# Tail of the software pipeline: where the last two tiles' transposed probabilities live in PSUM, and the scratch output of the variance pass

A Trainium2 kernel in raw Bass, reviewed for correctness before it was run.

## The reference

~~~python
import numpy as np
import jax
import jax.numpy as jnp
def _softmax(x, axis=-1):
    return jax.nn.softmax(x, axis=axis)
def _gelu(x):
    return jax.nn.gelu(x, approximate=True)
def _silu(x):
    return jax.nn.silu(x)
def _sigmoid(x):
    return jax.nn.sigmoid(x)
def _layernorm(x, axis=-1, eps=1e-05):
    m = jnp.mean(x, axis=axis, keepdims=True)
    v = jnp.var(x, axis=axis, keepdims=True)
    return (x - m) / jnp.sqrt(v + eps)
def _scatter_add(tgt, idx, src, axis=0):
    return tgt.at[idx].add(src)
def _segment_sum(src, seg, n):
    return jax.ops.segment_sum(src, seg, n)
kernel_name = 'mk_flamingo_gated_d1_seqx_r2_99710b'
def setup_inputs(seed: int=0):
    np.random.seed(seed)
    _w = jnp.asarray
    def _rec_inputs():
        import jax
        import jax.numpy as jnp
        _rk = jax.random.key(seed)
        x = -0.000125 + 0.9999 * jax.random.normal(jax.random.fold_in(_rk, 1), (4, 2048, 512), jnp.float32)
        _lenS = 2048 - jax.random.randint(jax.random.fold_in(_rk, 7), (4,), 0, max(1, 2048 // 4) + 1, jnp.int32)
        _lenS2 = 77 - jax.random.randint(jax.random.fold_in(_rk, 8), (4,), 0, max(1, 77 // 4) + 1, jnp.int32)
        _ctx_1024P = jax.random.normal(jax.random.fold_in(_rk, 11), (4, 16, 512), jnp.float32)
        _ctx_1024c = jax.random.dirichlet(jax.random.fold_in(_rk, 511), 0.3 * jnp.ones((16,), jnp.float32), (4, 77))
        _ctx_1024t = jnp.einsum('bsk,bkd->bsd', _ctx_1024c, _ctx_1024P)
        _ctx_1024t = _ctx_1024t * jax.lax.rsqrt(jnp.mean(jnp.square(_ctx_1024t)) + 1e-12) * 0.953939
        ctx_1024 = 4.13588e-05 + 0.999923 * (_ctx_1024t + 0.3 * jax.random.normal(jax.random.fold_in(_rk, 611), (4, 77, 512), jnp.float32))
        _g = jax.random.normal(jax.random.fold_in(_rk, 9001), (2, 1), jnp.float32)
        _g = jnp.sign(_g) * jnp.maximum(jnp.abs(_g), 1.0) + (_g == 0) * 1.0
        g_xattn = _g[0]
        g_ffn = _g[1]
        return (x, ctx_1024, g_xattn, g_ffn)
    x, ctx_1024, g_xattn, g_ffn = _rec_inputs()
    def _L0_xattn_setup():
        import jax, jax.numpy as jnp
        import numpy as np
        key = jax.random.key(seed)
        k1, k2 = jax.random.split(key)
        hidden_states = jax.random.normal(k1, (8, 2048, 512), dtype=jnp.float32)
        visual_hidden_state = jax.random.normal(k2, (8, 512, 512), dtype=jnp.float32)
        return {'hidden_states': hidden_states, 'visual_hidden_state': visual_hidden_state}
    _L0_xattn_all = _L0_xattn_setup()
    _L0_xattn_in = {k: v for k, v in _L0_xattn_all.items() if k in ()}
    del _L0_xattn_all
    def _L0_ffn_setup():
        import jax, jax.numpy as jnp
        import numpy as np
        ALPHA = 1.0
        key = jax.random.key(seed)
        ks = jax.random.split(key, 7)
        B, S, IN, OUT = (8, 4096, 512, 512)
        RANK, DDIM, UDIM = (4, 100, 50)
        return {'hidden_states': jax.random.normal(ks[0], (B, S, IN), dtype=jnp.float32), 'W': jax.random.normal(ks[1], (OUT, IN), dtype=jnp.float32) * 0.02, 'b': jax.random.normal(ks[2], (OUT,), dtype=jnp.float32) * 0.02, 'lora_down': jax.random.normal(ks[3], (RANK, DDIM), dtype=jnp.float32) * 0.1, 'lora_up': jax.random.normal(ks[4], (UDIM, RANK), dtype=jnp.float32) * 0.1, 'down_aux': jax.random.normal(ks[5], (DDIM, IN), dtype=jnp.float32) * 0.03, 'up_aux': jax.random.normal(ks[6], (OUT, UDIM), dtype=jnp.float32) * 0.03}
    _L0_ffn_all = _L0_ffn_setup()
    _L0_ffn_in = {k: v for k, v in _L0_ffn_all.items() if k in ('W', 'b', 'lora_down', 'lora_up', 'down_aux', 'up_aux')}
    del _L0_ffn_all
    return {'x': x, 'ctx_1024': ctx_1024, 'g_xattn': g_xattn, 'g_ffn': g_ffn, 'L0_ffn_W': _L0_ffn_in['W'], 'L0_ffn_b': _L0_ffn_in['b'], 'L0_ffn_lora_down': _L0_ffn_in['lora_down'], 'L0_ffn_lora_up': _L0_ffn_in['lora_up'], 'L0_ffn_down_aux': _L0_ffn_in['down_aux'], 'L0_ffn_up_aux': _L0_ffn_in['up_aux']}
def reference(x, ctx_1024, g_xattn, g_ffn, L0_ffn_W, L0_ffn_b, L0_ffn_lora_down, L0_ffn_lora_up, L0_ffn_down_aux, L0_ffn_up_aux):
    import jax
    import jax.numpy as jnp
    def _L0_xattn_ref(hidden_states, visual_hidden_state):
        import jax, jax.numpy as jnp
        import numpy as np
        fusion_scores = jnp.einsum('bsd,bvd->bsv', hidden_states, visual_hidden_state)
        fusion_probs = jax.nn.softmax(fusion_scores, axis=-1)
        fusion_output = jnp.einsum('bsv,bvd->bsd', fusion_probs, visual_hidden_state)
        return fusion_output
    def _L0_ffn_ref(hidden_states, W, b, lora_down, lora_up, down_aux, up_aux):
        import jax, jax.numpy as jnp
        import numpy as np
        ALPHA = 1.0
        lilora_weight = up_aux @ (lora_up @ (lora_down @ down_aux))
        base = jnp.einsum('bsi,oi->bso', hidden_states, W) + b
        delta = jnp.einsum('bsi,oi->bso', hidden_states, lilora_weight)
        return base + ALPHA * delta
    x = x + jnp.tanh(g_xattn[0]) * _L0_xattn_ref(_layernorm(x, axis=-1), ctx_1024)
    x = x + jnp.tanh(g_ffn[0]) * _L0_ffn_ref(_layernorm(x, axis=-1), L0_ffn_W, L0_ffn_b, L0_ffn_lora_down, L0_ffn_lora_up, L0_ffn_down_aux, L0_ffn_up_aux)
    return x
_drawn_inputs = setup_inputs
def setup_inputs(seed=0):
    import zlib
    import numpy as np
    out = dict(_drawn_inputs(seed))
    spreads = {}
    factors = {'L0_ffn_b': 4.324,
     'L0_ffn_lora_down': 3.111,
     'L0_ffn_lora_up': 3.38,
     'L0_ffn_down_aux': 3.202,
     'L0_ffn_up_aux': 3.347}
    for name, (base, spread) in spreads.items():
        noise = np.random.default_rng([zlib.crc32(name.encode()), seed]).standard_normal(out[name].shape)
        drawn = base * np.exp(spread * noise) if base else spread * noise
        out[name] = jnp.asarray(drawn.astype(out[name].dtype))
    for name, factor in factors.items():
        out[name] = (out[name] * factor).astype(out[name].dtype)
    return out
~~~

## The kernel before

This version failed with a data race:

~~~text
PsumBankConflict: PSUM bank conflict (core 0): Activation READ(y_ps) and the earlier PE WRITE(y_ps) both use PSUM bank 4, partitions 0-31, and nothing orders them: the earlier instruction is PE instruction #2045 and engine Activation is only synchronized with PE instructions through #2033. Two engines may not access one 2048-byte PSUM bank within the same 32-partition quadrant at the same time, reads included and whether or not their bytes overlap (here partitions 0-127 on PE and 0-95 on Activation): the bank is one single-ported RAM per partition and the hardware does not arbitrate. On trn2 the NEFF runs to completion and NRT reports TRAINIUM_NC_ERROR_TYPE_PSUM_COLLISION (NRT_EXEC_COMPLETED_WITH_ERR, code 1004), a colliding read can return corrupted data and a colliding Activation or DVE write is mostly dropped; measured for every pairing of a PE write, an Activation read or write and a DVE read or write in one block, clean across quadrants and across banks. Order the two with a semaphore wait, or put them on different banks. (neuron-cc's scheduler fences such pairs, in a pass concourse does not run; Tile serializes the accesses to each PSUM bank.)
Prior Instruction I-4243 :  PE Matmult out=[dt.float32@y_ps_set+2048:[[3072, 128], [1, 256]]] in=[dt.float32r@wc_set+3540:[[4720, 128], [1, 256]], dt.float32r@xT_set+2944:[[4096, 128], [1, 128]]] start_tensor_calc=False stop_tensor_calc=True tile_size=(128, 128) tile_position=(0, 0)  update:S[x_done]++1
[cut]
~~~

~~~python
from contextlib import ExitStack
import concourse.bass as bass
from concourse import mybir
F32 = mybir.dt.float32
F32R = mybir.dt.float32r
ALU = mybir.AluOpType
ACT = mybir.ActivationFunctionType
AX = mybir.AxisListType
P = 128
EPS = 1e-5
XRING = 8
UNIT = 2
ORING = 4
TRING = 4
YRING = 3
def build_kernel(nc, x, xt_in, ctx_in, W, b_gates, low_in, low_out, out):
    B, S, D = x.shape
    V = ctx_in.shape[1]
    LR = low_in.shape[1] - D
    U = low_out.shape[0]
    LQ = 32
    KC = D // P
    TB = S // P
    T = B * TB
    HB = XRING
    STATS, ROWS, CENTRE, TURN, PRODUCT, TAKE, SWITCH = HB, HB + 1, HB + 2, HB + 3, HB + 4, HB + 5, 2 * HB - 1
    H = D // 2
    VP = V + 1
    Q = P // 2
    R = V - Q
    K0 = 96 + R
    DMAS = 5
    assert TB == 2 * HB and V + R <= 96 and D == 512
    x_units = x.rearrange("b (u p n) d -> (b u) p n d", p=P, n=UNIT)
    out_units = out.rearrange("b (u p n) d -> (b u) p n d", p=P, n=UNIT)
    with ExitStack() as stack:
        def sb(name, shape, dt=F32):
            return stack.enter_context(nc.sbuf_tensor(name, shape, dt))
        def ps(name, shape, dt=F32):
            return stack.enter_context(nc.psum_tensor(name, shape, dt))
        def sem(name):
            return stack.enter_context(nc.semaphore(name))
        ident = sb("ident", [P, P])
        b_row = sb("b_row", [P, D + 2])
        tg = sb("tg", [P, 2])
        half_neg = sb("half_neg", [P, 2])
        eps = sb("eps", [P, 2])
        bias_g = sb("bias_g", [P, D])
        low_in_sb = sb("low_in_sb", [low_in.shape[0], LR + D])
        low_out_sb = sb("low_out_sb", [U, LR + D])
        up_st = sb("up_st", [LR, D], F32R)
        dn_st = sb("dn_st", [LR, D], F32R)
        dn_bn = sb("dn_bn", [LR, 6])
        dn_mv = sb("dn_mv", [LR, 2])
        w_rows = sb("w_rows", [P, KC, D])
        w_cent = sb("w_cent", [P, KC, D])
        w_bn = sb("w_bn", [P, 2, 6])
        w_mv = sb("w_mv", [P, 2, 2])
        w_nmean = sb("w_nmean", [P, 2])
        wc = sb("wc", [P, KC, 2, D + VP], F32R)
        c_rows = sb("c_rows", [V, D])
        c_bn = sb("c_bn", [V, 6])
        c_mv = sb("c_mv", [V, 2])
        c_cent = sb("c_cent", [V, D])
        ct = sb("ct", [P, 2, KC, V], F32R)
        v_hi = sb("v_hi", [V, 2 * D], F32R)
        v_lo = sb("v_lo", [V, 2 * D], F32R)
        stacks = sb("stacks", [P, 2, 2, 2 * D], F32R)
        x_sb = sb("x_sb", [P, XRING, D])
        xt_raw = sb("xt_raw", [P, XRING // UNIT, UNIT, KC, P])
        xT = sb("xT", [P, TRING, 2, KC, P], F32R)
        bn = sb("bn", [P, 2, 6])
        stat = sb("stat", [P, 4, 3])
        stat_eps = sb("stat_eps", [P, 4, 2])
        rs = sb("rs", [P, 4, 2])
        s_max = sb("s_max", [P, 2])
        neg_max = sb("neg_max", [P, 2])
        expd = sb("expd", [P, 2, Q + V])
        e_sum = sb("e_sum", [P, 2])
        e_inv = sb("e_inv", [P, 2])
        p_ext = sb("p_ext", [P, 2, 2 * V])
        pT = sb("pT", [P, 2, 2, P], F32R)
        x1 = sb("x1", [P, 2, D])
        x1_sum = sb("x1_sum", [P, 2])
        x1_nmean = sb("x1_nmean", [P, 2])
        squares = sb("squares", [P, D])
        x1_bias = sb("x1_bias", [P, 4, D])
        o_sb = sb("o_sb", [P, ORING, D])
        y_ps = ps("y_ps", [P, YRING, 2, D])
        a_ps = ps("a_ps", [P, D])
        c_ps = ps("c_ps", [P, D])
        ct_ps = c_ps[:, 0:KC * V].rearrange("p (c v) -> p c v", c=KC)
        def y_half(k, h):
            return y_ps[:, k % YRING, h, :]
        def y_both(k):
            return y_ps[:, k % YRING, :, 0:H]
        def scores(k):
            return y_half(k, 1)[:, H:H + V]
        def p_transposed(k):
            return y_half(k, 0)[:, H:H + P]
        def twice(k):
            e = expd[:, k % 2, 0:1]
            return bass.AP(tensor=e.tensor, offset=e.offset, ap=[e.ap[0], [Q, 2], [1, V]])
        def cw_ps(n):
            return a_ps[0:V, :] if n == 0 else c_ps[0:V, :]
        def w_bank(c):
            return y_ps[:, 1 + c // 2, c % 2, :]
        ld_x = [sem(f"ld_x{i}") for i in range(XRING // UNIT)]
        st_o = [sem(f"st_o{i}") for i in range(ORING // UNIT)]
        ld_w = [sem(f"ld_w{i}") for i in range(2)]
        ld_b, ld_gates, ld_in, ld_out, ld_ctx = (sem(n) for n in ("ld_b", "ld_gates", "ld_in", "ld_out", "ld_ctx"))
        zeroed, ident_ok, tg_ok, biasg_ok = (sem(n) for n in ("zeroed", "ident_ok", "tg_ok", "biasg_ok"))
        low_mm, dn_own, dn_ok, up_hi_ok, up_ok = (sem(n) for n in ("low_mm", "dn_own", "dn_ok", "up_hi_ok", "up_ok"))
        w_centred = [sem(f"w_centred{i}") for i in range(2)]
        w_own, w_nmean_ok, w_tr, w_hi_ok, w_lo_ok = (sem(n) for n in ("w_own", "w_nmean_ok", "w_tr", "w_hi_ok", "w_lo_ok"))
        c_own, c_centred, c_tr, ct_hi_ok, ct_lo_ok = (sem(n) for n in ("c_own", "c_centred", "c_tr", "ct_hi_ok", "ct_lo_ok"))
        c_cols, cw_mm, v_hi_ok, v_lo_ok = (sem(n) for n in ("c_cols", "cw_mm", "v_hi_ok", "v_lo_ok"))
        stacked = [sem(f"stacked{i}") for i in range(2)]
        ld_xt = [sem(f"ld_xt{i}") for i in range(XRING // UNIT)]
        xh_ready, xl_ready, x_done = (sem(n) for n in ("xh_ready", "xl_ready", "x_done"))
        bn_ok, mv_ready, rs_own, rs_ready = (sem(n) for n in ("bn_ok", "mv_ready", "rs_own", "rs_ready"))
        max_own, nmax_ready, exp_done, inv_ready, p_ready = (
            sem(n) for n in ("max_own", "nmax_ready", "exp_done", "inv_ready", "p_ready"))
        expd_ok = sem("expd_ok")
        s_ready, pt_ready, pT_hi, pT_lo, a_ready, y_ready = (
            sem(n) for n in ("s_ready", "pt_ready", "pT_hi", "pT_lo", "a_ready", "y_ready"))
        last_x1b_ready = sem("last_x1b_ready")
        x1_ready, nmean_ready, var1_ready, x1b_ready, out_ready = (
            sem(n) for n in ("x1_ready", "nmean_ready", "var1_ready", "x1b_ready", "out_ready"))
        def all_tiles(step, prep, until=T + 1):
            for t in range(until):
                step(t, t)
                if t % TB >= HB and t < T - TB:
                    prep(t // TB + 1, t % TB)
        def switches(t, k):
            return t % TB == k and t < T - TB
        def real(t):
            return 0 <= t < T
        def first(t, n):
            return t < n
        def x_landed(eng, t, k):
            eng.wait_ge(ld_x[k % XRING // UNIT], 16 * (unit_turn(t, k, XRING) + 1))
        def xt_landed(eng, t, k):
            eng.wait_ge(ld_xt[k % XRING // UNIT], 16 * (unit_turn(t, k, XRING) + 1))
        def unit_turn(t, k, ring):
            return t // ring
        block = stack.enter_context(nc.Block())
        def load_w(eng, half):
            eng.dma_start(w_rows[:, 2 * half:2 * half + 2, :],
                          W.rearrange("(c p) d -> p c d", p=P)[:, 2 * half:2 * half + 2, :]).then_inc(ld_w[half], 16)
        @block.sync
        def _(sp):
            def load_x(u, slot):
                sp.dma_start(x_sb[:, UNIT * slot:UNIT * slot + UNIT, :],
                             x_units[u:u + 1].rearrange("o p n d -> p (o n) d")).then_inc(ld_x[slot], 16)
            def load_xt(u, slot):
                sp.dma_start(xt_raw[:, slot:slot + 1, :, :, :].rearrange("p o n c r -> p (o n c r)"),
                             xt_in[u:u + 1].rearrange("o p e -> p (o e)")).then_inc(ld_xt[slot], 16)
            def load_ctx(n):
                sp.dma_start(c_rows[:, :], ctx_in[n:n + 1].rearrange("o v d -> (o v) d")).then_inc(ld_ctx, 16)
            def stack_rows(n, part):
                if n == 0:
                    sp.wait_ge(zeroed, 1)
                else:
                    sp.wait_ge(y_ready, TB * n - (HB if part == 0 else 0))
                sp.wait_ge(v_hi_ok, 2 * n + 2)
                hi, lo, to = v_hi[:, :].bitcast(F32), v_lo[:, :].bitcast(F32), stacks[:, part, :, :].bitcast(F32)
                for rows, source in ((to[0:V, 0, :], hi), (to[96:K0, 0, :], hi[Q:V, :]), (to[0:Q, 1, :], hi[0:Q, :])):
                    sp.dma_start(rows, source).then_inc(stacked[part], 16)
                sp.wait_ge(v_lo_ok, 2 * n + 2)
                for rows, source in ((to[V:V + R, 0, :], lo[Q:V, :]), (to[Q:P, 1, :], lo[0:Q, :])):
                    sp.dma_start(rows, source).then_inc(stacked[part], 16)
            def unit(u):
                o, i, later = u % (ORING // UNIT), u % (XRING // UNIT), u + XRING // UNIT
                sp.wait_ge(out_ready, UNIT * u + UNIT)
                sp.dma_start(out_units[u].rearrange("p n d -> p (n d)"),
                             o_sb[:, UNIT * o:UNIT * o + UNIT, :].rearrange("p n d -> p (n d)")).then_inc(st_o[o], 16)
                if later < T // UNIT:
                    load_x(later, i)
                    sp.wait_ge(xl_ready, UNIT * u + UNIT)
                    load_xt(later, i)
            sp.dma_start(low_in_sb[:, :], low_in).then_inc(ld_in, 16)
            sp.dma_start(low_out_sb[:, :], low_out).then_inc(ld_out, 16)
            load_w(sp, 1)
            load_xt(0, 0)
            load_x(0, 0)
            for u in range(1, XRING // UNIT):
                load_xt(u, u)
                load_x(u, u)
            for part in range(2):
                stack_rows(0, part)
            NU = TB // UNIT
            for u in range(B * NU - 1):
                n, k = u // NU, u % NU
                if n < B - 1:
                    if k == 1:
                        sp.wait_ge(v_lo_ok, 2 * n + 2)
                        load_ctx(n + 1)
                    if k >= NU - 2:
                        stack_rows(n + 1, k - (NU - 2))
                unit(u)
            for n in range(UNIT):
                t = T - UNIT + n
                sp.wait_ge(out_ready, t + 1)
                sp.dma_start(out_units[T // UNIT - 1][:, n, :], o_sb[:, t % ORING, :]).then_inc(st_o[-1], 16)
            for i, s in enumerate(st_o):
                sp.wait_ge(s, 16 * (T // ORING) + (16 * (UNIT - 1) if i == len(st_o) - 1 else 0))
        @block.gpsimd
        def _(pool):
            pool.memset(ident[:, :], 0.0).then_inc(ident_ok, 1)
            pool.memset(half_neg[:, :], -0.5).then_inc(ident_ok, 1)
            pool.memset(eps[:, :], EPS).then_inc(ident_ok, 1)
            pool.wait_ge(ident_ok, 3)
            pool.affine_select(out=ident[:, :], in_=ident[:, :], compare_op=ALU.not_equal, fill=1.0,
                               base=0, pattern=[[-1, P]], channel_multiplier=1).then_inc(ident_ok, 1)
            pool.memset(stacks[:, :, 0, :].bitcast(F32), 0.0).then_inc(zeroed, 1)
            pool.memset(wc[:, :, :, D + V:D + VP].bitcast(F32), 0.0).then_inc(zeroed, 1)
            def x_lo(t, k):
                pool.wait_ge(xh_ready, t + 1)
                pool.tensor_tensor(xT[:, k % TRING, 1, :, :], xt_raw[:, k % XRING // UNIT, k % UNIT, :, :],
                                   xT[:, k % TRING, 0, :, :].bitcast(F32), ALU.subtract).then_inc(xl_ready, 1)
            def step(t, k):
                if real(t - 1) and real(t):
                    j, q = (k - 1) % 2, (k - 1) % 4
                    if first(t - 1, 1):
                        pool.wait_ge(biasg_ok, 1)
                    pool.wait_ge(x1_ready, t)
                    if not first(t, 5):
                        pool.wait_ge(out_ready, t - 4)
                    pool.tensor_tensor(x1_bias[:, q, :], x1[:, j, :], bias_g[:, :], ALU.add).then_inc(x1b_ready, 1)
                if not real(t):
                    if real(t + 2):
                        x_lo(t + 2, k + 2)
                q, a, b = (k + 2) % 4, 0 if real(t + 2) else 1, 2 if real(t - 1) else 1
                if real(t - 1):
                    pool.wait_ge(var1_ready, t)
                if real(t + 2):
                    pool.wait_ge(mv_ready, t + 3)
                pool.tensor_tensor(stat_eps[:, q, a:b], stat[:, q, 1 + a:1 + b], eps[:, a:b], ALU.add).then_inc(rs_own, 1)
                pool.wait_ge(rs_own, t + 3)
                pool.tensor_tensor(rs[:, q, a:b], stat_eps[:, q, a:b], half_neg[:, a:b], ALU.pow).then_inc(rs_ready, 1)
                if real(t) and real(t + 2):
                    x_lo(t + 2, k + 2)
            def prep(n, k):
                pass
            for k in (-2, -1):
                step(k, k)
            all_tiles(step, prep)
        @block.scalar
        def _(act):
            load_w(act, 0)
            act.dma_start(c_rows[:, :], ctx_in[0]).then_inc(ld_ctx, 16)
            act.dma_start(b_row[:, D:D + 2], b_gates[D:D + 2].partition_broadcast(P)).then_inc(ld_gates, 16)
            act.dma_start(b_row[:, 0:D], b_gates[0:D].partition_broadcast(P)).then_inc(ld_b, 16)
            def ctx_rows_hi(n):
                act.wait_ge(ld_ctx, 16 * n + 16)
                if n == 0:
                    act.wait_ge(tg_ok, 1)
                else:
                    for s in stacked:
                        act.wait_ge(s, 16 * DMAS * n)
                act.activation(v_hi[:, 0:D], c_rows[:, :], ACT.Copy, scale=tg[0:V, 0:1]).then_inc(v_hi_ok, 1)
            def ctx_product_hi(n):
                act.wait_ge(cw_mm, n + 1)
                act.activation(v_hi[:, D:2 * D], cw_ps(n), ACT.Copy, scale=tg[0:V, 0:1]).then_inc(v_hi_ok, 1)
            def prep(n, k):
                if k == TURN:
                    act.wait_ge(c_tr, n + 1)
                    act.activation(ct[:, 0, :, :], ct_ps, ACT.Copy).then_inc(ct_hi_ok, 1)
            def ctx_columns(n):
                if n == 0:
                    act.wait_ge(zeroed, 2)
                else:
                    act.wait_ge(s_ready, TB * n)
                act.wait_ge(ct_lo_ok, n + 1)
                for part in range(2):
                    act.activation(wc[:, :, part, D:D + V], ct[:, part, :, :].bitcast(F32), ACT.Copy).then_inc(c_cols, 1)
            def x_hi(t, k):
                xt_landed(act, t, k)
                if not first(t, TRING):
                    act.wait_ge(x_done, t - TRING + 1)
                act.activation(xT[:, k % TRING, 0, :, :], xt_raw[:, k % XRING // UNIT, k % UNIT, :, :], ACT.Copy)\
                    .then_inc(xh_ready, 1)
            def p_hi(t, k):
                act.wait_ge(pt_ready, t + 1)
                act.activation(pT[0:96, k % 2, 0, :], p_transposed(k)[0:96, :], ACT.Copy).then_inc(pT_hi, 1)
                act.activation(pT[Q:P, k % 2, 1, :], p_transposed(k)[0:Q, :], ACT.Copy).then_inc(pT_hi, 1)
            def exponents(t, k):
                j = k % 2
                act.wait_ge(nmax_ready, t + 1)
                if first(t, 1):
                    act.wait_ge(expd_ok, 1)
                act.activation(expd[:, j, 0:V], scores(k), ACT.Exp, bias=neg_max[:, j:j + 1],
                               scale=rs[:, k % 4, 0:1], accum_out=e_sum[:, j:j + 1]).then_inc(exp_done, 1)
            def probabilities(t, k):
                j = k % 2
                act.wait_ge(inv_ready, t + 1)
                act.activation(p_ext[:, j, :].rearrange("p (a v) -> p a v", a=2), twice(k), ACT.Copy,
                               scale=e_inv[:, j:j + 1]).then_inc(p_ready, 1)
            def variance(t, k):
                s = (k + 3) % 4
                act.wait_ge(nmean_ready, t + 1)
                act.activation(squares[:, :], x1[:, k % 2, :], ACT.Square, bias=x1_nmean[:, k % 2:k % 2 + 1],
                               scale=D ** -0.5, accum_out=stat[:, s, 2:3]).then_inc(var1_ready, 1)
            def step(t, k):
                if real(t - 1):
                    p_hi(t - 1, k - 1)
                if t == T:
                    variance(t - 2, k - 2)
                if switches(t, SWITCH):
                    ctx_columns(t // TB + 1)
                if real(t):
                    exponents(t, k)
                if real(t + 2):
                    x_hi(t + 2, k + 2)
                if real(t):
                    probabilities(t, k)
                if real(t - 1) and t != T - 1:
                    variance(t - 1, k - 1)
                if switches(t, STATS):
                    ctx_rows_hi(t // TB + 1)
                if switches(t, TAKE):
                    ctx_product_hi(t // TB + 1)
            act.wait_ge(ld_gates, 16)
            act.activation(tg[:, :], b_row[:, D:D + 2], ACT.Tanh).then_inc(tg_ok, 1)
            act.wait_ge(ld_w[1], 16)
            for i in range(2):
                act.activation(w_cent[:, 2 + i, :], w_rows[:, 2 + i, :], ACT.Copy, scale=-1.0 / D,
                               accum_out=w_nmean[:, i:i + 1]).then_inc(w_nmean_ok, 1)
            act.wait_ge(low_mm, 2)
            act.activation(up_st[:, :], c_ps[0:LR, :], ACT.Copy).then_inc(up_hi_ok, 1)
            for i in range(2):
                act.wait_ge(w_nmean_ok, i + 1)
                act.activation(w_cent[:, 2 + i, :], w_rows[:, 2 + i, :], ACT.Identity, bias=w_nmean[:, i:i + 1])\
                    .then_inc(w_centred[1], 1)
            for k in (0, 1):
                x_hi(k, k)
            act.wait_ge(tg_ok, 1)
            for c in range(KC):
                act.wait_ge(w_tr, c + 1)
                act.activation(wc[:, c, 0, 0:D], w_bank(c), ACT.Copy, scale=tg[:, 1:2]).then_inc(w_hi_ok, 1)
                if c == 0:
                    prep(0, TURN)
            ctx_rows_hi(0)
            ctx_columns(0)
            ctx_product_hi(0)
            act.wait_ge(ld_b, 16)
            act.activation(bias_g[:, :], b_row[:, 0:D], ACT.Copy, scale=tg[:, 1:2]).then_inc(biasg_ok, 1)
            all_tiles(step, prep)
        @block.tensor
        def _(pe):
            pe.wait_ge(ld_in, 16)
            pe.matmul(a_ps[0:LR, :], low_in_sb[:, 0:LR], low_in_sb[:, LR:LR + D], start=True, stop=True)\
                .then_inc(low_mm, 1)
            pe.wait_ge(ld_out, 16)
            pe.matmul(c_ps[0:LR, :], low_out_sb[:, 0:LR], low_out_sb[:, LR:LR + D], start=True, stop=True)\
                .then_inc(low_mm, 1)
            def prep(n, k):
                if k == TURN:
                    pe.wait_ge(c_centred, n + 1)
                    if n == 0:
                        pe.wait_ge(up_ok, 1)
                    else:
                        pe.wait_ge(v_lo_ok, 2 * n)
                    for c in range(KC):
                        mm = pe.transpose(ct_ps[:, c, :], c_cent[:, c * P:(c + 1) * P], ident[0:V, 0:V])
                    mm.then_inc(c_tr, 1)
                if k == PRODUCT:
                    pe.wait_ge(ct_hi_ok, n + 1)
                    if n:
                        pe.wait_ge(ct_lo_ok, n + 1)
                    m = 0
                    for c in range(KC):
                        for lhs, rhs in ((0, 0), (0, 1), (1, 0)):
                            if n == 0 and lhs == 1 and c == 0:
                                pe.wait_ge(ct_lo_ok, 1)
                            if n == 0 and lhs == 0:
                                pe.wait_ge(w_lo_ok if rhs else w_hi_ok, c + 1)
                            mm = pe.matmul(cw_ps(n), ct[:, lhs, c, :], wc[:, c, rhs, 0:D],
                                           start=(m == 0), stop=(m == 3 * KC - 1))
                            m += 1
                    mm.then_inc(cw_mm, 1)
            def x_product(t, k, h, chunks):
                n = H if h == 0 else H + VP
                for c in chunks:
                    for part, w in ((0, 0), (0, 1), (1, 0)):
                        mm = pe.matmul(y_half(k, h)[:, 0:n], xT[:, k % TRING, part, c, :], wc[:, c, w, h * H:h * H + n],
                                       start=(c == 0 and part == 0 and w == 0),
                                       stop=(c == KC - 1 and part == 1), skip_group_check=True)
                if chunks[-1] == KC - 1:
                    mm.then_inc(s_ready if h == 1 else x_done, 1)
            def p_transpose(t, k):
                pe.wait_ge(p_ready, t + 1)
                pe.matmul(p_transposed(k)[0:96, :], p_ext[:, k % 2, 0:96], ident[:, :],
                          is_transpose=True, start=False, stop=True, skip_group_check=True).then_inc(pt_ready, 1)
            def p_product(t, k):
                pe.wait_ge(pT_hi, 2 * t + 2)
                pe.wait_ge(pT_lo, 2 * t + 2)
                pair = k % TB // HB
                if k % HB == 0:
                    pe.wait_ge(stacked[pair], 16 * DMAS * (t // TB + 1))
                if not first(t, 1):
                    pe.wait_ge(x1_ready, t)
                rows = (K0, P)
                for s in range(2):
                    mm = pe.matmul(a_ps[:, :], pT[0:rows[s], k % 2, s, :], stacks[0:rows[s], pair, s, 0:D],
                                   start=(s == 0), stop=(s == 1))
                mm.then_inc(a_ready, 1)
                for h in (1, 0):
                    for s in range(2):
                        mm = pe.matmul(y_half(k, h)[:, 0:H], pT[0:rows[s], k % 2, s, :],
                                       stacks[0:rows[s], pair, s, D + h * H:D + (h + 1) * H],
                                       start=False, stop=(s == 1), skip_group_check=True)
                mm.then_inc(y_ready, 1)
            def step(t, k):
                if real(t):
                    pe.wait_ge(xl_ready, t + 1)
                    if not first(t, YRING):
                        pe.wait_ge(out_ready, t - YRING + 1)
                    if k % TB == 0:
                        pe.wait_ge(c_cols, 2 * (t // TB) + 2)
                    x_product(t, k, 1, range(0, 1))
                if real(t - 1):
                    p_transpose(t - 1, k - 1)
                if real(t):
                    x_product(t, k, 1, range(1, KC))
                    x_product(t, k, 0, range(0, KC // 2))
                if real(t - 1):
                    p_product(t - 1, k - 1)
                if real(t) and t != T - 2:
                    x_product(t, k, 0, range(KC // 2, KC))
            def last_two():
                a, b = T - 2, T - 1
                pe.wait_ge(xl_ready, b + 1)
                pe.wait_ge(out_ready, b - YRING + 1)
                x_product(b, b, 1, range(0, KC // 2))
                p_transpose(a, a)
                x_product(b, b, 1, range(KC // 2, KC))
                x_product(a, a, 0, range(KC // 2, KC))
                p_product(a, a)
                x_product(b, b, 0, range(0, 1))
                p_transpose(b, b)
                x_product(b, b, 0, range(1, KC))
                p_product(b, b)
            def w_transposes(half):
                for i in range(2):
                    pe.wait_ge(w_centred[half], i + 1)
                    o = 2 * half + i
                    for c in range(KC):
                        pe.matmul(w_bank(c)[:, o * P:(o + 1) * P], w_cent[:, o, c * P:(c + 1) * P], ident[:, :],
                                  is_transpose=True, start=(o == 0), stop=False, skip_group_check=True)
            pe.wait_ge(ident_ok, 4)
            w_transposes(0)
            w_transposes(1)
            pe.wait_ge(dn_ok, 1)
            pe.wait_ge(up_ok, 1)
            for c in range(KC):
                pe.matmul(w_bank(c), dn_st[:, c * P:(c + 1) * P], up_st[:, :], start=False, stop=True,
                          skip_group_check=True).then_inc(w_tr, 1)
            prep(0, TURN)
            prep(0, PRODUCT)
            all_tiles(step, prep, T - 1)
            last_two()
        @block.vector
        def _(dve):
            dve.memset(expd[:, :, :], 0.0).then_inc(expd_ok, 1)
            def ctx_rows_lo(n):
                dve.wait_ge(c_own, 2 * n + 1)
                dve.wait_ge(v_hi_ok, 2 * n + 1)
                dve.scalar_tensor_tensor(out=v_lo[:, 0:D], in0=c_rows[:, :], scalar=tg[0:V, 0:1],
                                         in1=v_hi[:, 0:D].bitcast(F32), op0=ALU.mult, op1=ALU.subtract)\
                    .then_inc(v_lo_ok, 1)
            def ctx_mean(n):
                dve.bn_aggr(c_mv[:, :], c_bn[:, :]).then_inc(c_own, 1)
            def prep(n, k):
                if k == STATS:
                    dve.wait_ge(ld_ctx, 16 * n + 16)
                    dve.bn_stats(c_bn[:, :], c_rows[:, :]).then_inc(c_own, 1)
                if k == ROWS:
                    ctx_rows_lo(n)
                    ctx_mean(n)
                if k == CENTRE:
                    dve.wait_ge(c_own, 2 * n + 2)
                    dve.tensor_scalar(c_cent[:, :], c_rows[:, :], c_mv[:, 0:1], None, ALU.subtract)\
                        .then_inc(c_centred, 1)
                if k == TURN:
                    dve.wait_ge(ct_hi_ok, n + 1)
                    dve.tensor_tensor(ct[:, 1, :, :], ct_ps, ct[:, 0, :, :].bitcast(F32), ALU.subtract)\
                        .then_inc(ct_lo_ok, 1)
                if k == TAKE:
                    dve.wait_ge(v_hi_ok, 2 * n + 2)
                    dve.scalar_tensor_tensor(out=v_lo[:, D:2 * D], in0=cw_ps(n), scalar=tg[0:V, 0:1],
                                             in1=v_hi[:, D:2 * D].bitcast(F32), op0=ALU.mult, op1=ALU.subtract)\
                        .then_inc(v_lo_ok, 1)
            def row_stats(t, k):
                x_landed(dve, t, k)
                dve.bn_stats(bn[:, k % 2, :], x_sb[:, k % XRING, :]).then_inc(bn_ok, 1)
                dve.wait_ge(bn_ok, t + 1)
                dve.bn_aggr(stat[:, k % 4, 0:2], bn[:, k % 2, :]).then_inc(mv_ready, 1)
            def maxima(t, k):
                j = k % 2
                dve.wait_ge(s_ready, t + 1)
                dve.reduce_max(s_max[:, j:j + 1], scores(k), AX.X).then_inc(max_own, 1)
                dve.wait_ge(max_own, t + 1)
                dve.wait_ge(rs_ready, t + 1)
                dve.tensor_scalar(neg_max[:, j:j + 1], s_max[:, j:j + 1], rs[:, k % 4, 0:1], -1.0,
                                  ALU.mult, ALU.mult).then_inc(nmax_ready, 1)
            def x1_rows(t, k):
                j = k % 2
                dve.wait_ge(a_ready, t + 1)
                if not first(t, 2):
                    dve.wait_ge(var1_ready, t - 1)
                    dve.wait_ge(x1b_ready, t - 1)
                dve.scalar_tensor_tensor(out=x1[:, j, :], in0=a_ps[:, :], scalar=1.0, in1=x_sb[:, k % XRING, :],
                                         op0=ALU.mult, op1=ALU.add, accum_out=x1_sum[:, j:j + 1])\
                    .then_inc(x1_ready, 1)
            def x1_mean(t, k):
                j = k % 2
                dve.wait_ge(x1_ready, t + 1)
                dve.tensor_scalar(x1_nmean[:, j:j + 1], x1_sum[:, j:j + 1], -D ** -1.5, None, ALU.mult)\
                    .then_inc(nmean_ready, 1)
            def inverse(t, k):
                j = k % 2
                dve.wait_ge(exp_done, t + 1)
                dve.reciprocal(e_inv[:, j:j + 1], e_sum[:, j:j + 1]).then_inc(inv_ready, 1)
            def p_lo(t, k):
                j, r = k % 2, p_transposed(k)
                dve.wait_ge(pT_hi, 2 * t + 1)
                dve.tensor_tensor(pT[96:K0, j, 0, :], r[Q:V, :], pT[Q:V, j, 0, :].bitcast(F32), ALU.subtract)\
                    .then_inc(pT_lo, 1)
                dve.wait_ge(pT_hi, 2 * t + 2)
                dve.tensor_tensor(pT[0:Q, j, 1, :], r[0:Q, :], pT[0:Q, j, 0, :].bitcast(F32), ALU.subtract)\
                    .then_inc(pT_lo, 1)
            def output(t, k):
                q = k % 4
                dve.wait_ge(y_ready, t + 1)
                dve.wait_ge(rs_ready, t + 4)
                if t == T - 1:
                    dve.wait_ge(last_x1b_ready, 1)
                else:
                    dve.wait_ge(x1b_ready, t + 1)
                if not first(t, ORING):
                    dve.wait_ge(st_o[q // UNIT], 16 * unit_turn(t, k, ORING))
                dve.scalar_tensor_tensor(out=o_sb[:, q, :].rearrange("p (h d) -> p h d", h=2), in0=y_both(k),
                                         scalar=rs[:, (k + 3) % 4, 1:2],
                                         in1=x1_bias[:, q, :].rearrange("p (h d) -> p h d", h=2),
                                         op0=ALU.mult, op1=ALU.add).then_inc(out_ready, 1)
            def step(t, k):
                if real(t):
                    maxima(t, k)
                if real(t - 2) and t < T - 1:
                    output(t - 2, k - 2)
                if real(t):
                    inverse(t, k)
                if real(t - 1):
                    x1_rows(t - 1, k - 1)
                    x1_mean(t - 1, k - 1)
                if real(t + 2):
                    row_stats(t + 2, k + 2)
                if not real(t):
                    dve.tensor_tensor(x1_bias[:, (k - 1) % 4, :], x1[:, (k - 1) % 2, :], bias_g[:, :], ALU.add)\
                        .then_inc(last_x1b_ready, 1)
                if real(t):
                    p_lo(t, k)
                if t >= T - 1:
                    output(t - 2, k - 2)
                if t == T:
                    output(t - 1, k - 1)
            dve.wait_ge(ld_w[0], 16)
            for c in range(2):
                dve.bn_stats(w_bn[:, c, :], w_rows[:, c, :]).then_inc(w_own, 1)
            for c in range(2):
                dve.wait_ge(w_own, c + 1)
                dve.bn_aggr(w_mv[:, c, :], w_bn[:, c, :]).then_inc(w_own, 1)
            for c in range(2):
                dve.wait_ge(w_own, 2 + c + 1)
                dve.tensor_scalar(w_cent[:, c, :], w_rows[:, c, :], w_mv[:, c, 0:1], None, ALU.subtract)\
                    .then_inc(w_centred[0], 1)
            dve.wait_ge(low_mm, 1)
            dve.bn_stats(dn_bn[:, :], a_ps[0:LR, :]).then_inc(dn_own, 1)
            dve.wait_ge(dn_own, 1)
            dve.bn_aggr(dn_mv[:, :], dn_bn[:, :]).then_inc(dn_own, 1)
            dve.wait_ge(dn_own, 2)
            dve.tensor_scalar(dn_st[:, :], a_ps[0:LR, :], dn_mv[:, 0:1], None, ALU.subtract).then_inc(dn_own, 1)
            dve.wait_ge(dn_own, 3)
            dve.scalar_tensor_tensor(out=dn_st[2 * LQ:LR, :], in0=a_ps[2 * LQ:LR, :], scalar=dn_mv[2 * LQ:LR, 0:1],
                                     in1=dn_st[2 * LQ:LR, :].bitcast(F32), op0=ALU.subtract, op1=ALU.subtract)\
                .then_inc(dn_ok, 1)
            dve.wait_ge(up_hi_ok, 1)
            dve.tensor_tensor(up_st[LQ:2 * LQ, :], c_ps[LQ:2 * LQ, :], up_st[LQ:2 * LQ, :].bitcast(F32),
                              ALU.subtract).then_inc(up_ok, 1)
            prep(0, STATS)
            dve.wait_ge(c_own, 1)
            ctx_mean(0)
            prep(0, CENTRE)
            dve.wait_ge(tg_ok, 1)
            for c in range(KC):
                dve.wait_ge(w_hi_ok, c + 1)
                dve.scalar_tensor_tensor(out=wc[:, c, 1, 0:D], in0=w_bank(c), scalar=tg[:, 1:2],
                                         in1=wc[:, c, 0, 0:D].bitcast(F32), op0=ALU.mult, op1=ALU.subtract)\
                    .then_inc(w_lo_ok, 1)
                if c == 0:
                    prep(0, TURN)
            ctx_rows_lo(0)
            row_stats(0, 0)
            prep(0, TAKE)
            row_stats(1, 1)
            all_tiles(step, prep)
def kernel(x, ctx_1024, g_xattn, g_ffn, L0_ffn_W, L0_ffn_b, L0_ffn_lora_down, L0_ffn_lora_up,
           L0_ffn_down_aux, L0_ffn_up_aux):
    import numpy as np
    import concourse.bacc as bacc
    from concourse.bass_utils import run_bass_kernel_spmd
    nc = bacc.Bacc("TRN2", target_bir_lowering=False, num_devices=1)
    def thrice(a):
        wide = np.zeros((a.shape[0], 64 + a.shape[1]), a.dtype)
        for q in range(3):
            wide[:, 32 * q:32 * q + a.shape[1]] = a
        return wide
    b, n, d = x.shape
    xt = np.reshape(x, (b * n // (UNIT * 128), 128, UNIT, d // 128, 128))
    xt = np.reshape(np.transpose(xt, (0, 4, 2, 3, 1)), (b * n // (UNIT * 128), 128, UNIT * d))
    ins = {
        "x": x, "xt": xt, "ctx": ctx_1024, "w": L0_ffn_W,
        "b_gates": np.concatenate([L0_ffn_b, g_xattn, g_ffn]),
        "low_in": np.concatenate([thrice(np.transpose(L0_ffn_lora_down)), L0_ffn_down_aux], axis=1),
        "low_out": np.concatenate([thrice(L0_ffn_lora_up), np.transpose(L0_ffn_up_aux)], axis=1),
    }
    arrays, args = {}, []
    for name, a in ins.items():
        arrays[f"in_{name}"] = np.ascontiguousarray(a)
        args.append(nc.dram_tensor(f"in_{name}", arrays[f"in_{name}"].shape, mybir.dt.from_np(arrays[f"in_{name}"].dtype),
                                   kind="ExternalInput").ap())
    out = nc.dram_tensor("out", x.shape, F32, kind="ExternalOutput").ap()
    build_kernel(nc, *args, out)
    r = run_bass_kernel_spmd(nc, [arrays], core_ids=[0])
    return r.results[0]["out"]
~~~

## The change

The last two tiles run in a special order on the tensor engine, which interleaves the transposes of the probabilities with the remaining x products. The change moves the transposed probabilities of these two tiles out of the y bank and into the context bank `c_ps`, idle by then, in separate 128-column slices and with `start=True`. The x products of those tiles can then go on while ScalarE and VectorE take the transposes out. The scratch output of the Square pass gets two slots, because the last two variance passes run back to back.

~~~diff
--- before.py
+++ after.py
@@ -82,9 +82,9 @@
         pT = sb("pT", [P, 2, 2, P], F32R)
         x1 = sb("x1", [P, 2, D])
         x1_sum = sb("x1_sum", [P, 2])
         x1_nmean = sb("x1_nmean", [P, 2])
-        squares = sb("squares", [P, D])
+        squares = sb("squares", [P, 2, D])
         x1_bias = sb("x1_bias", [P, 4, D])
         o_sb = sb("o_sb", [P, ORING, D])
         y_ps = ps("y_ps", [P, YRING, 2, D])
         a_ps = ps("a_ps", [P, D])
@@ -96,8 +96,10 @@
             return y_ps[:, k % YRING, :, 0:H]
         def scores(k):
             return y_half(k, 1)[:, H:H + V]
         def p_transposed(k):
+            if k >= T - 2:
+                return c_ps[:, (k - T + 2) * P:(k - T + 3) * P]
             return y_half(k, 0)[:, H:H + P]
         def twice(k):
             e = expd[:, k % 2, 0:1]
             return bass.AP(tensor=e.tensor, offset=e.offset, ap=[e.ap[0], [Q, 2], [1, V]])
@@ -299,9 +301,9 @@
                                scale=e_inv[:, j:j + 1]).then_inc(p_ready, 1)
             def variance(t, k):
                 s = (k + 3) % 4
                 act.wait_ge(nmean_ready, t + 1)
-                act.activation(squares[:, :], x1[:, k % 2, :], ACT.Square, bias=x1_nmean[:, k % 2:k % 2 + 1],
+                act.activation(squares[:, k % 2, :], x1[:, k % 2, :], ACT.Square, bias=x1_nmean[:, k % 2:k % 2 + 1],
                                scale=D ** -0.5, accum_out=stat[:, s, 2:3]).then_inc(var1_ready, 1)
             def step(t, k):
                 if real(t - 1):
                     p_hi(t - 1, k - 1)
@@ -391,9 +393,9 @@
                     mm.then_inc(s_ready if h == 1 else x_done, 1)
             def p_transpose(t, k):
                 pe.wait_ge(p_ready, t + 1)
                 pe.matmul(p_transposed(k)[0:96, :], p_ext[:, k % 2, 0:96], ident[:, :],
-                          is_transpose=True, start=False, stop=True, skip_group_check=True).then_inc(pt_ready, 1)
+                          is_transpose=True, start=(t >= T - 2), stop=True, skip_group_check=True).then_inc(pt_ready, 1)
             def p_product(t, k):
                 pe.wait_ge(pT_hi, 2 * t + 2)
                 pe.wait_ge(pT_lo, 2 * t + 2)
                 pair = k % TB // HB
~~~

## The check

The check is the build for the chip, then a run in the instruction-level simulator with its race detector on. The run must end, and the outputs must be finite and agree with the reference within bounds. The ways it can end:

A. it passes
B. a data race: two accesses to the same memory (SBUF, PSUM or DRAM) that nothing orders, a PSUM bank conflict among them
C. a semaphore race: a wait that different increments can meet, or an increment or clear that is not ordered with a wait and can change what the wait sees
D. deadlock or hang: instructions wait on each other for ever, whether the build finds the cycle, the simulator stops, or the run times out
E. NaN or inf turns up in an output or on the way
F. wrong values: finite, but they differ from the reference by more than the check allows
G. a read of memory that was never written or still holds another tile's data, or an access out of bounds
H. the build refuses the kernel: no space, an operand or instruction that the hardware rules do not allow, or a check of the builder such as low-precision accumulation
I. the chip stops the program with an error

## The review, before the run

Sizes: T = 64, a = 62, b = 63. `y_ps` is banks 0-5, `a_ps` bank 6, `c_ps` bank 7. Tile 62 owns banks 4/5 and tile 63 banks 0/1.

**Old conflict.** `last_two` transposes tile 62, then runs `x_product(a, a, 0, range(KC // 2, KC))` into bank 4 while `p_hi(62)` read bank 4. Now `p_hi(62)` and `p_lo(62)` read bank 7. No matmul between the transpose and `p_product(a, a)` touches bank 7. Tile 63 is alike: its later h=0 chunks go to bank 0 and its transpose to bank 7.

**Bank 7 reuse, the place deserving least trust.**
- The last earlier readers are `ctx_product_hi(3)` and `prep(3, TAKE)` at t = 45. PE has since waited on later ScalarE and VectorE increments (`p_ready`, `x1_ready`).
- `p_transpose(63)` writes bank 7 again, after `p_product(a, a)`. That waits `pT_hi` >= 126 and `pT_lo` >= 126, so all four reads of tile 62's slice are over.
- ScalarE against VectorE: the first `p_lo` read (partitions 64-76) waits `2 * t + 1`. It may overlap only ScalarE's second read (partitions 0-63), in other quadrants. The second `p_lo` read waits `2 * t + 2`. The Trainium skill's PSUM page makes bank × quadrant the unit of collision, so this is clean.

**Written bits.** `start=True` clears only bank 7 and overwrites partitions 0-95, which covers every row read. The second clear loses nothing, because nothing accumulates there. Banks 4 and 0 get one `start` each, at c == 0; the split chunks and `p_product` accumulate on them.

**Other banks.**
- Bank 1: `x_product(63, 1)` follows `out_ready` >= 61, so `output(60)` has finished. Scores(63) is read after `s_ready` 64, and PE next writes bank 1 in `p_product(63)`, after `p_ready` 64.
- Bank 6: `p_product(63)` waits `x1_ready` >= 63.
- `output(61)` reads banks 2/3 and `output(62)` banks 4/5; PE writes neither pair afterwards.

**`squares`.** Variances 62 and 63 are adjacent on ScalarE at t == T; they use slots 0 and 1. Slot 1's previous writer, variance(61), is ordered through `var1_ready` >= 62 in `x1_rows(63)` and then `nmean_ready` 64. Slot 0 is likewise ordered through `var1_ready` >= 61. `stat` columns go to slots 1 and 2, so they differ too.

**Other tail reuse.**
- `x1[1]` is rewritten by `x1_rows(63)` after `var1_ready` and `x1b_ready` >= 62.
- VectorE's `x1_bias` slot 3 was last read by `output(59)`. PE's wait on `out_ready` 61 comes back to VectorE through `s_ready` 64. Its read of `x1` follows the `x1_ready` >= 64 wait in `x1_mean`.
- Pool step 64 rewrites `rs` slot 2 without an `out_ready` wait. It waits `var1_ready` >= 64, reached through `nmean_ready` 64, which follows `output(59)`.
- `xT` slots 2 and 3 are never overwritten after tile 63 is loaded.

**Counts and progress.**
- `x_done` and `s_ready` end at 64, and `pT_hi` and `pT_lo` at 128.
- `x1b_ready` ends at 63, and tile 63 uses `last_x1b_ready`.
- `rs_ready` ends at 67, which is what `output(63)` asks for.
- `st_o[1]` ends at 240 + 32 = 272, the final wait. The tile-62 store starts only after `output(62)` has seen 240, so its increments cannot stand in for an older store.
- PE needs `out_ready` 61, given in VectorE step 62 before `p_lo(62)`. `p_lo(63)` precedes `output(61)`, and nothing before `p_lo(63)` needs that output. `variance(62)` sits after `p_hi(63)`, and only pool step 63 and the final outputs wait for it. No cycle found.

**Space, indices, numerics.** SBUF comes to about 155 KiB per partition. The slices are `c_ps[:, 0:128]` and `[:, 128:256]`. PE, ScalarE and VectorE all pass k = t to `p_transposed`. The arithmetic is unchanged.

The remaining risk is that the reordered tail beyond the old failure point may not have been run.

Chances: A 0.87, B 0.06, C 0.02, D 0.02, E 0.005, F 0.015, G 0.005, H 0.004, I 0.001.

Forecast: A.

## The result

The version passed the check. It also gave the right result on a Trainium2 chip.

## Why

**The old failure, decoded.** The message's output offset 2048 with a row of 3072 is slot 2, half 0 of `y_ps`, which is bank 4 and belongs to tile 62 (62 % 3 = 2). The offsets 2944 in `xT` and 3540 in `wc` are slot 2, part 1, chunk 3 and chunk 3, weight part 0. That is the last matmul of `x_product(a, a, 0, range(KC // 2, KC))` in `last_two`.

In code order twelve matmuls follow `p_transpose(a, a)`: six from `x_product(b, b, 1, range(KC // 2, KC))` and six from this call. Counting back twelve from #2045 gives #2033, the last instruction ScalarE had synchronized with. So ScalarE waited only for the transpose, through `pt_ready`, while PE went on writing the same bank.

**Why bank 4 is clean now.** For k >= T - 2, `p_transposed` returns a slice of `c_ps`. PE, ScalarE and VectorE all reach the transpose through that function, so all moved together. Bank 4 then has no reader until `output(62)`, which waits for `y_ready`. Tile 63 had the same shape in bank 0, with `x_product(b, b, 0, range(1, KC))` after `p_transpose(b, b)`. The change covers both; moving only tile 62 would have left that pair unordered (not run).

**Why bank 7 is clean.** Between `p_transpose(a, a)` and `p_transpose(b, b)`, PE writes only the `y_ps` banks and `a_ps`. Before the second transpose, `p_product(a, a)` waits for `pT_hi` and `pT_lo` at 2 * 62 + 2 = 126. Each rises by two per tile, so both readers of tile 62 have finished. The wait for `p_ready` at 64 in `p_transpose(b, b)` also lies behind both readers: `probabilities(63)` follows `p_hi(62)` on ScalarE and waits for `inverse(63)`, which follows `p_lo(62)` on VectorE. The separate column slices alone would give no such order, because a conflict goes by bank and quadrant.

The earlier use of `c_ps`, for the last context block, ends with the TAKE reads at t = 32 + 13 = 45. PE has since waited for later increments of both readers.

**The start flag.** In the `y_ps` bank the transpose needs `start=False`. The bank holds an open sum in its first 256 columns, and a clear would make the next matmul overwrite it. In `c_ps` the last context product left bits set, and `start=(t >= T - 2)` makes the transpose overwrite. By the general rule `start=False` would add to stale data there. The Trainium skill's PSUM page does not say outright whether a 4-byte transpose adds, and no run tried it. The second clear in bank 7 costs nothing, since bits are cleared and not data, and nothing accumulates there.

**The scratch rows.** At t == T, ScalarE issues `variance(62)` and `variance(63)` with no wait that puts the first's completion before the second. `variance(63)` waits for `nmean_ready` 64, behind `x1_rows(63)`, which asks only for `var1_ready` >= 62, that is `variance(61)`. With `squares[:, k % 2, :]` the previous writer of slot 1 is `variance(61)`, which that wait covers. Slot 0 is covered likewise by `var1_ready` >= 61.

**What the runs settle.** The run before shows the bank 4 conflict. The passing run shows that the race detector finds nothing unordered in the whole kernel and that the values agree. Several edits came at once, so it is not settled whether one-slot `squares` would have been reported, or whether `start=True` was necessary.

## On a chip

A simulator pass leaves open real engine timing; the Trainium skill's PSUM page says that collisions can corrupt reads near the edge of the overlap even without an error, and that bits persist between kernels. Here the waits and the start flags in the code cover both, and the reported chip run gave the right result, though how many runs that was is not shown.

## The review in hindsight

The forecast was right. The step that decided it was to list what PE issues between each transpose and the product that waits for its readers: "No matmul between the transpose and `p_product(a, a)` touches bank 7." Together with "That waits `pT_hi` >= 126 and `pT_lo` >= 126" it closes both the old conflict and the new reuse of the bank, and it treats tile 63 as well as tile 62.

The `squares` paragraph found the right waits, `var1_ready` >= 62 and >= 61, rather than relying on ScalarE's program order.

One part is thin. "Written bits" says what `start=True` clears but not why it is used in `c_ps`, where the last context product leaves bits set. That did not alter the forecast. The closing doubt about a reordered tail that may not have been run was reasonable, since the earlier run failed inside that tail.

## What to carry to other kernels

When a pipeline's tail is reordered, list for every PSUM bank what TensorE writes between handing data to a reader and the wait that shows the reader has finished; disjoint columns of one bank are no protection. When an output moves to another bank, decide its start flag again from what that bank holds: an open sum must not be cleared, and bits left by earlier work must not be inherited. For scratch outputs that nobody reads, check too that their writers are ordered or kept apart, above all where a tail brings two of them next to each other.
